# A change to a kernel

A Trainium2 kernel in raw Bass. Each change is traced through the code before it is run; then its result is given, and at the end why.

## The inputs

From the reference program:

~~~python
kernel_name = 'mk_seq_preln_d1_jaxref_r8_34f60e'
_drawn_inputs = setup_inputs
def setup_inputs(seed: int=0):
    np.random.seed(seed)
    _w = jnp.asarray
    def _L0_attn_setup():
        import jax, jax.numpy as jnp
        import numpy as np
        EPS = 1e-05
        NUM_HEADS = 16
        FEATURE_DIM = 16
        CHUNK = 64
        def _phi(x):
            f = x.shape[-1]
            return (x[..., :, None] * x[..., None, :]).reshape(*x.shape[:-1], f * f)
        key = jax.random.key(seed)
        ks = jax.random.split(key, 5)
        b, l, d = (4, 256, 128)
        h, f = (NUM_HEADS, FEATURE_DIM)
        hd = d // h
        scale = 0.02
        return {'hidden_states': jax.random.normal(ks[0], (b, l, d), jnp.float32), 'Wq': jax.random.normal(ks[1], (d, h * f), jnp.float32) * scale, 'Wk': jax.random.normal(ks[2], (d, h * f), jnp.float32) * scale, 'Wv': jax.random.normal(ks[3], (d, h * hd), jnp.float32) * scale, 'Wo': jax.random.normal(ks[4], (h * hd, d), jnp.float32) * scale}
    _L0_attn_in = _L0_attn_setup()
    def _L0_ffn_setup():
        import jax, jax.numpy as jnp
        import numpy as np
        B, S, D, E, K = (4, 256, 128, 8, 2)
        H = 4 * D
        key = jax.random.key(seed)
        ks = jax.random.split(key, 4)
        sc = lambda n: 1.0 / np.sqrt(n)
        return {'x': jax.random.normal(ks[0], (B, S, D), jnp.float32), 'gate_w': jax.random.normal(ks[1], (D, E), jnp.float32) * sc(D), 'gate_b': jnp.zeros((E,), jnp.float32), 'w1': jax.random.normal(ks[2], (E, D, H), jnp.float32) * sc(D), 'b1': jnp.zeros((E, H), jnp.float32), 'w2': jax.random.normal(ks[3], (E, H, D), jnp.float32) * sc(H), 'b2': jnp.zeros((E, D), jnp.float32)}
    _L0_ffn_in = _L0_ffn_setup()
    _d = {'L0_attn_hidden_states': _L0_attn_in['hidden_states'], 'L0_attn_Wq': _L0_attn_in['Wq'], 'L0_attn_Wk': _L0_attn_in['Wk'], 'L0_attn_Wv': _L0_attn_in['Wv'], 'L0_attn_Wo': _L0_attn_in['Wo'], 'L0_ffn_gate_w': _L0_ffn_in['gate_w'], 'L0_ffn_gate_b': _L0_ffn_in['gate_b'], 'L0_ffn_w1': _L0_ffn_in['w1'], 'L0_ffn_b1': _L0_ffn_in['b1'], 'L0_ffn_w2': _L0_ffn_in['w2'], 'L0_ffn_b2': _L0_ffn_in['b2']}
    _x0 = _d['L0_attn_hidden_states']
    _d['L0_attn_hidden_states'] = jax.random.normal(jax.random.fold_in(jax.random.key(seed), 1), (16, 256, 128), dtype=_x0.dtype)
    del _x0
    return _d
def setup_inputs(seed=0):
    import zlib
    import numpy as np
    out = dict(_drawn_inputs(seed))
    spreads = {'L0_ffn_gate_b': (0.0, 0.1), 'L0_ffn_b1': (0.0, 0.1), 'L0_ffn_b2': (0.0, 0.1)}
    factors = {}
    for name, (base, spread) in spreads.items():
        noise = np.random.default_rng([zlib.crc32(name.encode()), seed]).standard_normal(out[name].shape)
        drawn = base * np.exp(spread * noise) if base else spread * noise
        out[name] = jnp.asarray(drawn.astype(out[name].dtype))
    for name, factor in factors.items():
        out[name] = (out[name] * factor).astype(out[name].dtype)
    return out
~~~

## The kernel

This version passes the check below. Parts that the changes do not touch are left out, as marked.

~~~python
import math
import numpy as np
import concourse.bass as bass
from concourse import mybir
from contextlib import ExitStack
def after(engine, semaphore, count):
    if not (isinstance(count, int) and count <= 0):
        engine.wait_ge(semaphore, count)
def attention_moe_kernel(nc, x, Wq, Wk, Wv, Wo, gate_w, gate_b, w1, b1, w2, b2, out):
    fp32 = mybir.dt.float32
    bf16 = mybir.dt.bfloat16
    i32 = mybir.dt.int32
# ... lines 13 to 15 left out
    NB, L, D = x.shape
    P = 128
    NTK = L // P
    H, F, HD = 16, 16, 8
    E, _, FF = w1.shape
    FC = FF // P
# ... lines 22 to 26 left out
    HG = P // F
    NG = H // HG
    GROUPS = 4
    GH = H // GROUPS
    STRIP = 32
    SUB = 16
    SW = L + P
    PAIR = 2
    NP = NB // PAIR
    PT = PAIR * NTK
    DE = D + E
# ... lines 38 to 49 left out
    WIDE = WORDS * PACK
# ... lines 51 to 53 left out
    with ctx:
        def sb(name, shape, dt=fp32):
            return ctx.enter_context(nc.sbuf_tensor(name, shape, dt))
        def sem(name):
            return ctx.enter_context(nc.semaphore(name))
        wq_sb = sb("wq_sb", [P, H * F])
        wk_sb = sb("wk_sb", [P, H * F])
        wv_sb = sb("wv_sb", [P, DE])
        wo_sb = sb("wo_sb", [P, DE])
        woT = sb("woT", [P, D])
        gw_sb = sb("gw_sb", [P, E])
# ... lines 65 to 71 left out
        centre = sb("centre", [P, P])
        before = sb("before", [P, P], bf16)
        ones = sb("ones", [P, P], bf16)
        minus_half = sb("minus_half", [P, PAIR, NTK])
        parity_i = sb("parity_i", [P, 1], i32)
        parity = sb("parity", [P, 2])
        number1_i = sb("number1_i", [P, E], i32)
        number1 = sb("number1", [P, E])
        ties = sb("ties", [P, E, E])
        base = sb("base", [P, E])
        pad_rows = sb("pad_rows", [P, PADDED, ROWW])
        tile_i = sb("tile_i", [1, WIDE], i32)
        tile_no = sb("tile_no", [1, WIDE])
        tile_row = sb("tile_row", [1, WIDE])
        upto = sb("upto", [1, E, E])
# ... lines 87 to 93 left out
        xn = [sb(f"xn{i}", [P, NTK, D]) for i in range(2)]
        xnT = [sb(f"xnT{i}", [P, L]) for i in range(2)]
        q_sb = [sb(f"q_sb{i}", [P, NG * L]) for i in range(2)]
        k_sb = [[sb(f"k_sb{i}{r}", [P, NG * L]) for r in range(2)] for i in range(2)]
        v_ext = [sb(f"v_ext{i}", [P, NTK, 2, H // 2, STRIP]) for i in range(2)]
        scores = [sb(f"scores{g}", [P, GH, 3, P]) for g in range(GROUPS)]
        u_sb = sb("u_sb", [P, L // STRIP, NG, 2, SUB])
        den = sb("den", [P, NG * L // STRIP, 2])
        rden = sb("rden", [P, NG * L // STRIP, 2])
        o_sb = sb("o_sb", [P, L // STRIP, NG, 2, HD])
        oT = sb("oT", [P, L])
# ... lines 105 to 135 left out
        step_b = sb("step_b", [1, E])
        tile_row_b = sb("tile_row_b", [1, WIDE])
        xr = [sb(f"xr{i}", [P, ROWW]) for i in range(XR)]
        xw = [sb(f"xw{i}", [P, D]) for i in range(2)]
        xwT = [sb(f"xwT{i}", [P, P]) for i in range(XWT)]
        hT = [sb(f"hT{i}", [P, FF]) for i in range(2)]
        y_sb = [sb(f"y_sb{i}", [P, D]) for i in range(Y)]
        sc = ctx.enter_context(nc.psum_tensor("sc", [P, GH, 512], fp32))
# ... lines 144 to 149 stand in the diff
        wk_in = sem("wk_in")
        wq_in = sem("wq_in")
        wo_in = sem("wo_in")
        wv_in = sem("wv_in")
        gate_in = sem("gate_in")
        bias_in = sem("bias_in")
        moe_w = sem("moe_w")
        pads_in = [sem(f"pads_in{i}") for i in range(REGION // (PADDED * P) + 1)]
        pool_const = sem("pool_const")
        pool_step = sem("pool_step")
        dve_const = sem("dve_const")
        gate_step = sem("gate_step")
        gate_made = sem("gate_made")
# ... lines 163 to 170 left out
        q_done = sem("q_done")
        k_done = sem("k_done")
        half_q = sem("half_q")
        half_k = sem("half_k")
        half_q_ready = sem("half_q_ready")
        half_k_ready = [sem(f"half_k_ready{r}") for r in range(2)]
        q_ready = sem("q_ready")
        k_ready = [sem(f"k_ready{r}") for r in range(2)]
# ... lines 179 to 222 left out
        CORE, LATE, TAIL, LOGITS, CHOICE, SEND = 1, 2, 3, 4, 5, 6
# ... lines 224 to 226 left out
        def pair_of(p, lag):
            return (p - lag) // PAIR if 0 <= p - lag < NB and (p - lag) % PAIR == 0 else None
        def ln1_count(b):
            return b + 1 if b < PAIR else b // PAIR + PAIR
        def of_pair(t, k):
            return t[:, PAIR * k:PAIR * k + PAIR]
# ... lines 233 to 243 left out
            if t >= 0:
                engine.wait_ge(y_out[t % Y], 16 * (t // Y + 1))
        block = ctx.enter_context(nc.Block(no_gpsimd_drain=True))
        @block.sync
        def _(sp):
            def load_x(b):
                sp.dma_start(rows[:, b, :, 0:D], x[b].rearrange("(j p) d -> p j d", p=P)).then_inc(x_in[b], 16)
# ... lines 251 to 258 stand in the diff
            sp.dma_start(gb_sb[:, :], gate_b.partition_broadcast(P)).then_inc(bias_in, 16)
            for b in range(6, NB):
                load_x(b)
            sp.dma_start(w2_sb[:, :].rearrange("p (e c n) -> p e c n", e=E, c=FC),
                         w2.rearrange("e (c f) n -> f e c n", c=FC)).then_inc(moe_w, 16)
            sp.dma_start(b1_rows[:, :], b1.rearrange("e (c f) -> (e c) f", f=P)).then_inc(moe_w, 16)
            sp.dma_start(b2_sb[:, :], b2.rearrange("e n -> (e n)").partition_broadcast(P)).then_inc(moe_w, 16)
            sp.wait_ge(pool_const, 1)
            regions = region[0:E * REGION, :].rearrange("(e r) w -> e r w", e=E)
            for i in range(REGION // (PADDED * P)):
                lo = PADDED * P * i
                sp.dma_start(regions[:, lo:lo + PADDED * P, :].rearrange("e (p k) w -> p e (k w)", p=P),
                             pad_rows[:, :, :].rearrange("p k w -> p (k w)").unsqueeze(1)
                             .broadcast_to([P, E, PADDED * ROWW])).then_inc(pads_in[i], 16)
            sp.dma_start(region[E * REGION:E * REGION + P, :], pad_rows[:, 0, :]).then_inc(pads_in[-1], 16)
            def load_w1(t, e):
                after(sp, up_done, t - W1 + 1)
                sp.dma_start(w1_t[t % W1][:, :], w1[bass.ds(e, 1)].rearrange("e d n -> d (e n)")
                             ).then_inc(w1_in[t % W1], 16)
            def load_rows(t, row):
                written(sp, t - XR)
                sp.dma_start(xr[t % XR][:, :], region[bass.ds(row, P), :]).then_inc(xr_in[t % XR], 16)
            e = experts(sp, 0)
            row = loaded(sp, row_i[0][0:1, 0:WAVE], E * REGION)
            for t in range(4):
                load_w1(t, e[t])
            sp.wait_ge(rows_out[0], 16 * EARLY * PT)
# ... lines 286 to 291 left out
            e = e + experts(sp, 1)
            LEAD, SOME = 4, 4
            def places(t):
                t -= WAVE
                return loaded(sp, row_i[1][0:1, t:min(t + SOME, TILES - WAVE)], E * REGION)
            row = row + places(WAVE)
            for padded in pads_in:
                sp.wait_ge(padded, 16)
            sp.wait_ge(rows_out[1], 16 * (NP - EARLY) * PT)
# ... lines 301 to 303 left out
                        row = row + places(n)
                    load_rows(n, row[n])
                    if n == WAVE:
                        load_w1(t, e[t])
                if t > WAVE:
                    load_w1(t, e[t])
            for t in range(TILES - Y, TILES):
# ... lines 311 to 330 stand in the diff
                nc.scalar.activation(scores[g][:, :, :, :].rearrange("p c a t -> p c (a t)"), sc[:, :, 0:SW],
                                     ACT.Square, scale=Q_SCALE).then_inc(squared, 1)
            def exponent(k):
                act.wait_ge(shifted_ready, k + 1)
                after(act, onehot_ready, k)
                nc.scalar.activation(expo[:, :, :], shifted[:, :, :], ACT.Exp).then_inc(expo_ready, 1)
            def copy_xnT(b):
                act.wait_ge(tn_done, b + 1)
                after(act, v_done, b - 1)
                nc.scalar.copy(xnT[b % 2][:, :], p6[:, 0:L]).then_inc(xnT_ready, 1)
            def copy_q(b):
                act.wait_ge(q_done, b + 1)
                after(act, scored, GROUPS * (b - 1))
                nc.scalar.copy(q_sb[b % 2][:, :], p6[:, :]).then_inc(q_ready, 1)
            def part_k(b):
                act.wait_ge(k_done, b + 1)
                after(act, scored, GROUPS * (b - 1))
                nc.scalar.activation(k_sb[b % 2][0][:, :], p5[:, :], ACT.Copy, scale=parity[:, 0:1]).then_inc(k_ready[0], 1)
            def place_v(b):
                act.wait_ge(v_done, b + 1)
                after(act, av_done, GROUPS * (b - 1))
                for r in range(2):
                    ins = nc.scalar.copy(
                        v_ext[b % 2][:, :, r, :, SUB * r:SUB * r + HD],
                        projected[:, :, 0:D].rearrange("p j (x r d) -> p j x r d", r=2, d=HD)[:, :, :, r, :])
# ... lines 356 to 403 stand in the diff
            def copy_xwT(t):
                act.wait_ge(xwt_done, t + 1)
                after(act, up_done, t - XWT + 1)
                nc.scalar.copy(xwT[t % XWT][:, :], xw_bank[:, 0:P]).then_inc(xwT_ready, 1)
            def normalise(t):
                act.wait_ge(xr_in[t % XR], 16 * (t // XR + 1))
                after(act, xwt_done, t - 1)
                nc.scalar.activation(xw[t % 2][:, :], xr[t % XR][:, 0:D], ACT.Identity, bias=xr[t % XR][:, MEAN:MEAN + 1],
                                     scale=xr[t % XR][:, FACTOR:FACTOR + 1]).then_inc(xw_ready, 1)
            def relu_low(t, e):
                act.wait_ge(up_done, t + 1)
                after(act, down_done, t - 1)
# ... lines 416 to 420 left out
            nc.scalar.copy(b1_sb[:, :], xw_bank[:, 0:E * FC]).then_inc(b1_ready, 1)
# ... lines 422 to 439 left out
        def _(pool):
            nc.gpsimd.memset(ident[:, :], 0.0)
            nc.gpsimd.memset(before[:, :], 1.0)
            nc.gpsimd.memset(ones[:, :], 1.0)
            nc.gpsimd.memset(minus_half[:, :, :], -0.5)
            nc.gpsimd.memset(ties[:, :, :], -TINY)
            nc.gpsimd.memset(base[:, :], -float(REGION))
            nc.gpsimd.iota(parity_i[:, :], pattern=[[0, 1]], base=0, channel_multiplier=1).then_inc(pool_step, 1)
            pool.wait_ge(pool_step, 1)
            nc.gpsimd.affine_select(out=ident[:, :], in_=ident[:, :], compare_op=ALU.not_equal, fill=1.0,
                                    base=0, pattern=[[-1, P]], channel_multiplier=1).then_inc(pool_step, 1)
            nc.gpsimd.affine_select(out=before[:, :], in_=before[:, :], compare_op=ALU.is_gt, fill=0.0,
                                    base=0, pattern=[[1, P]], channel_multiplier=-1)
            nc.gpsimd.affine_select(out=ties[:, :, :], in_=ties[:, :, :], compare_op=ALU.is_gt, fill=TINY,
                                    base=0, pattern=[[1, E], [-1, E]], channel_multiplier=0)
            nc.gpsimd.iota(number1_i[:, :], pattern=[[1, E]], base=1, channel_multiplier=0)
            nc.gpsimd.iota(tile_i[:, :], pattern=[[1, WIDE]], base=0, channel_multiplier=0).then_inc(pool_step, 1)
            pool.wait_ge(pool_step, 3)
            nc.gpsimd.tensor_copy(number1[:, :], number1_i[:, :])
            nc.gpsimd.tensor_copy(tile_no[:, :], tile_i[:, :])
            def mask(b, g):
                pool.wait_ge(squared, GROUPS * b + g + 1)
                nc.gpsimd.affine_select(out=scores[g][:, :, 0:2, :], in_=scores[g][:, :, 0:2, :],
                                        compare_op=ALU.is_ge, fill=0.0, base=0,
                                        pattern=[[0, GH], [0, 2], [1, P]], channel_multiplier=-1).then_inc(masked, 1)
            def norm1_root(n, at):
                pool.wait_ge(ln1_stats, n)
                nc.gpsimd.tensor_scalar_add(ve1[:, at, :], mv1[:, at, :, 1], LN_EPS).then_inc(ln1_var, 1)
                pool.wait_ge(ln1_var, n)
                nc.gpsimd.tensor_tensor(rstd1[:, at, :], ve1[:, at, :], minus_half[:, 0:at.stop - at.start, :],
                                        ALU.pow).then_inc(ln1_rstd, 1)
            def norm2_root(k):
                pool.wait_ge(ln2_stats, PAIR * k + PAIR)
# ... lines 473 to 477 left out
            def scatter(b):
                pool.wait_ge(slots_ready, b // PAIR + 1)
                if b % PAIR == 0:
                    reach = [min(-(-PT * P * k // (PADDED * P)), REGION // (PADDED * P)) for k in (b // PAIR, b // PAIR + 1)]
                    for i in range(*reach):
                        pool.wait_ge(pads_in[i], 16)
                for j in range(NTK):
                    nc.gpsimd.indirect_dma_start(
                        out=region, out_offset=bass.IndirectOffsetOnAxis(ap=slot_i[:, b, j:j + 1], axis=0),
                        in_=rows[:, b, j, :], in_offset=None).then_inc(rows_out[b // (PAIR * EARLY)], 16)
            nc.gpsimd.memset(pad_rows[:, :, :], 0.0)
            nc.gpsimd.iota(rows[:, :, :, IDCOL].bitcast(i32), pattern=[[L, NB], [P, NTK]], base=0,
                           channel_multiplier=1).then_inc(pool_step, 1)
            pool.wait_ge(pool_step, 4)
            nc.gpsimd.memset(pad_rows[:, :, IDCOL].bitcast(i32), NOWHERE).then_inc(pool_const, 1)
            for b in range(PAIR):
                norm1_root(b + 1, slice(b, b + 1))
# ... lines 495 to 499 left out
                    in_=y_sb[t % Y][:, :], in_offset=None,
                    bounds_check=TOK - 1, oob_is_err=False).then_inc(y_out[t % Y], 16)
            for p in PERIODS:
                core, send, roots1, logits = of(p, CORE), of(p, SEND), pair_of(p, -3), pair_of(p, LOGITS)
                if p == NB:
                    scatter(send)
                if core is not None:
# ... lines 507 to 513 stand in the diff
                if logits is not None:
# ... lines 515 to 520 stand in the diff
                    mask(core, 3)
            norm2_root(NP - 1)
            scatter(NB - 4)
            scatter(NB - 3)
            for t in range(TILES):
                if t == 6:
                    scatter(NB - 2)
                    scatter(NB - 1)
                send_result(t)
        @block.vector
        def _(dve):
            def norm1_stats(batches, n):
                for b in batches:
                    dve.wait_ge(x_in[b], 16)
                    for j in range(NTK):
                        ins = nc.vector.bn_stats(stats1[:, b, j, :], rows[:, b, j, 0:D])
                ins.then_inc(ln1_step, 1)
                dve.wait_ge(ln1_step, n)
                for b in batches:
                    for j in range(NTK):
                        ins = nc.vector.bn_aggr(mv1[:, b, j, :], stats1[:, b, j, :])
                ins.then_inc(ln1_stats, 1)
            def norm1_apply(b):
                dve.wait_ge(ln1_rstd, ln1_count(b))
                after(dve, tn_done, b - 1)
                for j in range(NTK):
                    ins = nc.vector.tensor_scalar(xn[b % 2][:, j, :], rows[:, b, j, 0:D], mv1[:, b, j, 0:1],
                                                  rstd1[:, b, j:j + 1], ALU.subtract, ALU.mult)
                ins.then_inc(xn_ready, 1)
                nc.vector.tensor_tensor(std1[:, b, :], ve1[:, b, :], rstd1[:, b, :], ALU.mult)
            dve.wait_ge(pool_step, 1)
            nc.vector.tensor_single_scalar(parity_i[:, :], parity_i[:, :], F, op=ALU.bitwise_and).then_inc(dve_const, 1)
            dve.wait_ge(dve_const, 1)
            nc.vector.tensor_scalar(parity[:, 0:1], parity_i[:, :], 0.0, None, ALU.is_equal)
            nc.vector.tensor_scalar(parity[:, 1:2], parity_i[:, :], 0.0, None, ALU.is_gt)
            for k in range(PACK):
                nc.vector.memset(powers[:, k:k + 1], float(E ** k))
# ... lines 558 to 586 stand in the diff
                                        std1[:, b, :].unsqueeze(2).broadcast_to([P, NTK, E]),
                                        ALU.mult).then_inc(raw_ready, 1)
            def spread(b):
                dve.wait_ge(av_done, GROUPS * (b + 1))
                nc.vector.transpose(u_sb[:, :, :, :, :].rearrange("p n g r w -> p g n (r w)"),
                                    av[:, :].rearrange("p (g n w) -> p g n w", g=NG, w=STRIP)).then_inc(u_ready, 1)
            def divide(b):
                dve.wait_ge(u_ready, b + 1)
                heads = u_sb[:, :, :, :, :].rearrange("p n g r w -> p (n g) r w")
                nc.vector.tensor_scalar_add(den[:, :, :], heads[:, :, :, HD], ATT_EPS).then_inc(den_step, 1)
# ... lines 597 to 599 left out
                nc.vector.tensor_tensor(o_sb[:, :, :, :, :].rearrange("p n g r d -> p (n g) r d"), heads[:, :, :, 0:HD],
                                        rden[:, :, :].unsqueeze(3).broadcast_to([P, NG * L // STRIP, 2, HD]),
                                        ALU.mult).then_inc(den_step, 1)
                dve.wait_ge(den_step, 3 * b + 3)
                after(dve, wo_done, b)
                nc.vector.transpose(oT[:, :], o_sb[:, :, :, :, :].rearrange("p n g r d -> p (n g r d)")).then_inc(oT_ready, 1)
            def residual(b):
                dve.wait_ge(wo_done, b + 1)
                nc.vector.tensor_tensor(rows[:, b, :, 0:D], projected[:, :, 0:D], rows[:, b, :, 0:D], ALU.add)
                dve.wait_ge(raw_ready, b + 1)
                nc.vector.tensor_tensor(raw[:, b, :, :], projected[:, :, D:DE], raw_x[:, b, :, :],
                                        ALU.add).then_inc(x2_ready, 1)
            def norm2_stats(b):
                dve.wait_ge(x2_ready, b + 1)
                for j in range(NTK):
                    ins = nc.vector.bn_stats(stats2[:, b, j, :], rows[:, b, j, 0:D])
# ... lines 616 to 620 left out
            def wide(ap):
                return ap.unsqueeze(2).broadcast_to([P, PT, E])
            def shared(ap):
                return ap.unsqueeze(1).broadcast_to([P, PT, E])
# ... lines 625 to 627 left out
            def route_logits(k):
# ... lines 629 to 631 left out
                then(1, nc.vector.tensor_tensor(scaled[:, :, :], of_pair(raw, k).rearrange("p b j e -> p (b j) e"),
                                                wide(flat(of_pair(rstd2, k))), ALU.mult))
                then(2, nc.vector.tensor_tensor(logit[:, :, :], scaled[:, :, :], shared(gb_sb[:, :]), ALU.add))
                then(3, nc.vector.reduce_max(top[:, :], logit[:, :, :], AX.X))
                after(dve, expo_ready, k)
                nc.vector.tensor_tensor(shifted[:, :, :], logit[:, :, :], wide(top[:, :]),
                                        ALU.subtract).then_inc(shifted_ready, 1)
            def route_ahead(k):
                def then(n, ins):
                    logits_then(k, n, ins)
                then(4, nc.vector.tensor_tensor(gap[:, :, :, :], logit[:, :, :].unsqueeze(2).broadcast_to([P, PT, E, E]),
                                                logit[:, :, :].unsqueeze(3).broadcast_to([P, PT, E, E]), ALU.subtract))
                then(5, nc.vector.tensor_tensor(ahead[:, :, :, :], gap[:, :, :, :],
                                                ties[:, :, :].unsqueeze(1).broadcast_to([P, PT, E, E]), ALU.is_ge))
            def route_best(k):
# ... lines 647 to 649 left out
                then(7, nc.vector.scalar_tensor_tensor(out=best[:, :, :], in0=rank[:, :, :], scalar=1.5,
                                                       in1=shared(number1[:, :]), op0=ALU.is_lt, op1=ALU.mult))
# ... lines 652 to 688 left out
            def route_rows(k):
# ... lines 690 to 697 left out
                nc.vector.scalar_tensor_tensor(out=flat(of_pair(slot_i, k)), in0=chosen[:, :], scalar=float(REGION),
                                               in1=taken[:, 1, :], op0=ALU.mult, op1=ALU.add).then_inc(slots_ready, 1)
# ... lines 700 to 704 left out
            def table_parts(bank):
                at, parts = 0, []
# ... lines 707 to 712 left out
            def over_tiles(ap):
                return ap.unsqueeze(1).broadcast_to([1, WIDE, E])
            def whole(lacking):
                return (P - 1 if lacking else 0) / P - 0.5 + 0.5 / P
            def first_counts(parts):
                ntile, step = parts[0:2]
                dve.wait_ge(counts_read, EARLY)
                dve.wait_ge(q_ready, NB)
                tabled(nc.vector.tensor_scalar(ntile_i[:, :], base[0:1, :], 1.0 / P, REGION / P + whole(False),
                                               ALU.mult, ALU.add))
                tabled(nc.vector.tensor_copy(ntile, ntile_i[:, :]))
                nc.vector.tensor_scalar(step, ntile, -float(P), float(REGION), ALU.mult, ALU.add)
            def second_counts(parts):
                ntile, step = parts[0:2]
                dve.wait_ge(counts_read, NP)
                tabled(nc.vector.scalar_tensor_tensor(out=ntile_i[:, :], in0=base[0:1, :], scalar=1.0 / P,
                                                      in1=less[:, :], op0=ALU.mult, op1=ALU.add))
                tabled(nc.vector.tensor_copy(ntile, ntile_i[:, :]))
                nc.vector.scalar_tensor_tensor(out=step, in0=ntile, scalar=-float(P), in1=step_b[:, :],
                                               op0=ALU.mult, op1=ALU.add)
            def tiles_before(parts):
                ntile, step, cum = parts[0:3]
                tabled(nc.vector.tensor_tensor(below[:, :, :], upto[:, :, :],
                                               ntile.unsqueeze(1).broadcast_to([1, E, E]), ALU.mult))
                tabled(nc.vector.reduce_sum(cum, below[:, :, :], AX.X))
            def tiles_passed(parts):
                step, cum, tile_e, skipped = parts[1], parts[2], parts[4], parts[5]
                tabled(nc.vector.tensor_tensor(passed[:, :, :], tile_no[:, :].unsqueeze(2).broadcast_to([1, WIDE, E]),
                                               over_tiles(cum), ALU.is_ge))
                nc.vector.reduce_sum(tile_e, passed[:, :, :], AX.X)
                tabled(nc.vector.tensor_tensor(skipped, passed[:, :, :], over_tiles(step), ALU.mult))
            def tiles_packed(parts):
                tile_e, skipped, skip, weighted = parts[4:8]
                nc.vector.reduce_sum(skip, skipped, AX.X)
                tabled(nc.vector.scalar_tensor_tensor(
                    out=weighted, in0=tile_e.rearrange("p (n k) -> p n k", n=WORDS), scalar=float(E - 1),
                    in1=powers[:, :].unsqueeze(1).broadcast_to([1, WORDS, PACK]), op0=ALU.min, op1=ALU.mult))
            def table_done(parts, w, at):
                skip, weighted, packed, t_row = parts[6:10]
                nc.vector.reduce_sum(packed, weighted, AX.X)
                tabled(nc.vector.tensor_tensor(t_row, skip, at[:, :], ALU.add))
                nc.vector.tensor_scalar(row_i[w][:, :], t_row, float(E * REGION), None, ALU.min)
                nc.vector.tensor_copy(expert_i[w][:, :], packed).then_inc(table_ready[w], 1)
            def first_left(parts):
                cum, had, first_b, more = parts[2], parts[3], parts[4][:, 0:1], parts[6][:, 0:E]
                rest = REGION / P + whole(True)
                tabled(nc.vector.tensor_scalar(upto_w[:, 1:E + 1], cum, float(WAVE), None, ALU.min))
                tabled(nc.vector.scalar_tensor_tensor(out=had[:, 0:E], in0=cum, scalar=float(WAVE), in1=upto_w[:, 0:E],
                                                      op0=ALU.min, op1=ALU.subtract))
                nc.vector.memset(had[:, E:E + 1], 0.0)
                nc.vector.tensor_scalar(first_b, had[:, 0:1], float(P), None, ALU.mult)
                tabled(nc.vector.tensor_scalar(less[:, :], had[:, 0:E], -1.0, rest, ALU.mult, ALU.add))
                tabled(nc.vector.tensor_tensor(more, had[:, 1:E + 1], less[:, :], ALU.add))
                nc.vector.tensor_scalar(step_b[:, :], more, float(P), REGION - P * rest, ALU.mult, ALU.add)
                nc.vector.tensor_tensor(tile_row_b[:, :], tile_row[:, :], first_b.broadcast_to([1, WIDE]),
                                        ALU.add).then_inc(left_ready, 1)
            first, second = table_parts(p6), table_parts(p7)
            for p in PERIODS:
                if p == NB:
                    first_counts(first)
                    tiles_before(first)
                    tiles_passed(first)
                    tiles_packed(first)
                    table_done(first, 0, tile_row)
# ... lines 777 to 787 stand in the diff
                if tail is not None:
                    residual(tail)
                    norm2_stats(tail)
                if choice is not None:
                    route_sum(choice)
                    route_score(choice)
# ... lines 794 to 799 stand in the diff
                if p == NB:
                    first_left(first)
                if new is not None and new > 0:
                    part_k(new)
                    gate_x(new)
                if choice is not None:
                    route_place(choice)
                    route_taken(choice)
                    route_rows(choice)
                if logits is not None:
# ... lines 810 to 814 left out
            def relu_high(t, e):
                dve.wait_ge(up_done, t + 1)
                after(dve, down_done, t - 1)
                for c in range(FC // 2, FC):
                    at = (c - FC // 2) * P
                    ins = nc.vector.tensor_scalar(hT[t % 2][:, c * P:(c + 1) * P], up_bank[t % 2][1][:, at:at + P],
                                                  b1_sb[:, bass.ds(e * FC + c, 1)], 0.0, ALU.add, ALU.max)
                ins.then_inc(hT_high, 1)
            def begin_y(t, e):
                written(dve, t - Y)
                nc.vector.tensor_tensor(y_sb[t % Y][:, :], xr[t % XR][:, 0:D], b2_sb[:, bass.ds(e * D, D)],
                                        ALU.add).then_inc(y_begun, 1)
            def end_y(t):
                dve.wait_ge(down_done, t + 1)
                dve.wait_ge(y_begun, t + 1)
                nc.vector.tensor_tensor(y_sb[t % Y][:, :], down_bank[t % 2][:, 0:D], y_sb[t % Y][:, :],
# ... lines 831 to 882 left out
        def _(pe):
            def mm(o, l, r, start=True, stop=True):
                return nc.tensor.matmul(o, lhsT=l, rhs=r, start=start, stop=stop)
            def transpose(o, i):
                return nc.tensor.transpose(o, i, ident[:, :])
            def score_group(b, g):
                if b == 0 and g == 0:
                    pe.wait_ge(half_q_ready, 1)
                if b == 0 and g < 2:
                    pe.wait_ge(half_k_ready[g], 1)
                if g == (2 if b == 0 else 0):
                    pe.wait_ge(q_ready, b + 1)
                if b == 0 and g >= 2 or b > 0 and g < 2:
                    pe.wait_ge(k_ready[g % 2], b + 1)
                after(pe, squared, GROUPS * b + g)
                q, k, at = q_sb[b % 2], k_sb[b % 2][g % 2], (g // 2) * L
                for c in range(GH):
                    strip = slice(STRIP * c, STRIP * (c + 1))
                    mm(sc[:, c, P:SW], k[strip, at:at + P], q[strip, at:at + L])
                for c in range(GH):
                    strip = slice(STRIP * c, STRIP * (c + 1))
                    last = mm(sc[:, c, 0:P], k[strip, at + P:at + L], q[strip, at + P:at + L])
                last.then_inc(scored, 1)
            def weigh(b, g):
                gg, r = g // 2, g % 2
                pe.wait_ge(masked, GROUPS * b + g + 1)
# ... lines 909 to 916 stand in the diff
                       scores[g][:, c, 1:3, :], start=r == 0, stop=False)
                for c in range(GH):
                    last = mm(av[STRIP * c:STRIP * (c + 1), half + P:half + L], v[:, 1, r, GH * gg + c, :],
                              scores[g][:, c, 0, :], start=False, stop=r == 1)
# ... lines 921 to 927 stand in the diff
            def project_q(b):
                pe.wait_ge(xnT_ready, b + 1)
                for g in range(NG):
                    last = mm(p6[:, g * L:(g + 1) * L], wq_sb[:, g * P:(g + 1) * P], xnT[b % 2][:, :])
                last.then_inc(q_done, 1)
            def project_k(b):
                after(pe, k_ready[1], b)
# ... lines 935 to 945 stand in the diff
            def project_o(b):
                pe.wait_ge(oT_ready, b + 1)
                after(pe, x2_ready, b)
                after(pe, raw_ready, min(b + 3, NB))
                after(pe, counts_read, min((b + LATE - CHOICE) // PAIR, NP - 3) + 1)
                if b == 0:
                    pe.wait_ge(gate_made, 3)
                for j in range(NTK):
                    last = mm(projected[:, j, :], oT[:, j * P:(j + 1) * P], wo_sb[:, :])
                last.then_inc(wo_done, 1)
            def prefix(k):
                pe.wait_ge(onehot_ready, k + 1)
                pe.wait_ge(x2_ready, min(PAIR * k + CHOICE - TAIL + 1, NB) if k < NP - 2 else NB)
                mm(counted, before[:, :], onehot[:, PT:2 * PT + 1, :], stop=False)
                for n in range(1, PT + 1):
                    last = mm(counted, ones[:, :], onehot[:, PT - n:2 * PT + 1 - n, :], start=False, stop=n == PT)
# ... lines 962 to 1000 stand in the diff
                if core is None:
                    continue
                if core == 0:
                    first_period()
                    continue
                score_group(core, 0)
                if tail is not None:
                    project_o(tail)
                if new is not None and new > 0:
                    project_q(new)
                score_group(core, 1)
                if late is not None:
                    weigh(late, 2)
                    weigh(late, 3)
                score_group(core, 2)
                if new is not None and new > 0:
                    project_k(new)
                if choice is not None:
                    prefix(choice)
                if new is not None and new > 0:
                    project_v(new)
                if nxt is not None and nxt > 0:
                    transpose_xn(nxt)
                score_group(core, 3)
                weigh(core, 0)
                weigh(core, 1)
            def transpose_xw(t):
                pe.wait_ge(xw_ready, t + 1)
                after(pe, xwT_ready, t)
                transpose(xw_bank[:, 0:P], xw[t % 2][:, :]).then_inc(xwt_done, 1)
            def go_up(t):
# ... lines 1032 to 1035 left out
                after(pe, hT_low, t - 1)
                after(pe, hT_high, t - 1)
                for c in range(FC):
                    at = (c % (FC // 2)) * P
                    last = mm(up_bank[t % 2][c // (FC // 2)][:, at:at + P], w1_t[t % W1][:, c * P:(c + 1) * P],
                              xwT[t % XWT][:, :])
                last.then_inc(up_done, 1)
            def go_down(t, e):
                pe.wait_ge(hT_low, t + 1)
                pe.wait_ge(hT_high, t + 1)
                after(pe, y_ready, t - 1)
                if t == 0:
                    pe.wait_ge(u_ready, NB)
                if t == 1:
                    pe.wait_ge(k_ready[1], NB)
                for c in range(FC):
                    last = mm(down_bank[t % 2][:, 0:D], hT[t % 2][:, c * P:(c + 1) * P],
                              w2_sb[:, bass.ds(e * (FC * D) + c * D, D)], start=c == 0, stop=c == FC - 1)
                last.then_inc(down_done, 1)
# ... lines 1055 to 1097 left out
~~~

## The check

Each version is built for the chip and then run in the instruction-level simulator with its race detector on. The run must end, and the outputs must be finite and agree with the reference within bounds. A version can fail by a data race, a semaphore race, a deadlock, NaN or inf, wrong values, a read of memory that it has not written, or a refusal by the build. The simulator fills memory that was never written with NaN and refuses most reads of bytes that still belong to an earlier tile.

## Change 1, to the kernel above

~~~diff
--- before.py
+++ after.py
@@ -144,6 +144,9 @@
         av, p5, p6, p7 = [ctx.enter_context(nc.psum_tensor(n, [P, 512], fp32)) for n in ("av", "p5", "p6", "p7")]
         projected = p7[:, 0:NTK * DE].rearrange("p (j d) -> p j d", j=NTK)
         counted = p7[:, NTK * DE:NTK * DE + (PT + 1) * E]
+        first_k = [p5[:, 0:L], av[:, 0:L]]
+        first_q = [p6[:, 0:L], av[:, L:2 * L]]
+        turned, centred, gated = p7[:, 0:D], p7[:, D:DE], p7[:, DE:DE + E]
         up_bank = [[sc[:, 0, :], sc[:, 1, :]], [sc[:, 2, :], sc[:, 3, :]]]
         xw_bank = p6[:, :]
         down_bank = [av[:, :], p5[:, :]]
@@ -251,8 +254,13 @@
             load_x(0)
             sp.dma_start(gw_sb[:, :], gate_w).then_inc(gate_in, 16)
             sp.dma_start(wk_sb[:, :], Wk).then_inc(wk_in, 16)
+            sp.dma_start(wq_sb[:, :], Wq).then_inc(wq_in, 16)
             load_x(1)
-            sp.dma_start(wq_sb[:, :], Wq).then_inc(wq_in, 16)
+            by_half = Wo.rearrange("(g c x) n -> g c x n", g=NG, x=2 * HD)
+            for c in range(GH):
+                for g in range(NG):
+                    at = STRIP * c + 2 * HD * g
+                    sp.dma_start(wo_sb[at:at + 2 * HD, 0:D], by_half[g, c]).then_inc(wo_in, 16)
             sp.dma_start(wv_sb[:, 0:D], Wv).then_inc(wv_in, 16)
             for b in range(2, 6):
                 load_x(b)
@@ -311,20 +319,15 @@
                 written(sp, t)
         @block.scalar
         def _(act):
-            by_half = Wo.rearrange("(g c x) n -> g c x n", g=NG, x=2 * HD)
-            for c in range(GH):
-                for g in range(NG):
-                    at = STRIP * c + 2 * HD * g
-                    act.dma_start(wo_sb[at:at + 2 * HD, 0:D], by_half[g, c]).then_inc(wo_in, 16)
             def copy_gate():
                 act.wait_ge(gate_step, 1)
-                nc.scalar.copy(wv_sb[:, D:DE], av[:, 0:E]).then_inc(gate_made, 1)
+                nc.scalar.copy(wv_sb[:, D:DE], centred).then_inc(gate_made, 1)
             def copy_woT():
                 act.wait_ge(gate_step, 2)
-                nc.scalar.copy(woT[:, :], p7[:, 0:D]).then_inc(gate_made, 1)
+                nc.scalar.copy(woT[:, :], turned).then_inc(gate_made, 1)
             def copy_gated_output():
                 act.wait_ge(gate_step, 3)
-                nc.scalar.copy(wo_sb[:, D:DE], av[:, E:2 * E]).then_inc(gate_made, 1)
+                nc.scalar.copy(wo_sb[:, D:DE], gated).then_inc(gate_made, 1)
             def square(b, g):
                 act.wait_ge(scored, GROUPS * b + g + 1)
                 after(act, av_done, GROUPS * (b - 1) + g + 1)
@@ -356,48 +359,48 @@
                 ins.then_inc(v_ready, 1)
             def half_keys(h, done, ready):
                 act.wait_ge(done, 1)
-                nc.scalar.activation(k_sb[0][0][:, h * L:(h + 1) * L], p5[:, h * L:(h + 1) * L], ACT.Copy,
+                nc.scalar.activation(k_sb[0][0][:, h * L:(h + 1) * L], first_k[h], ACT.Copy,
                                      scale=parity[:, 0:1]).then_inc(ready, 1)
-            def half_queries(h, done, ready):
-                act.wait_ge(done, 1)
-                nc.scalar.copy(q_sb[0][:, h * L:(h + 1) * L], p6[:, h * L:(h + 1) * L]).then_inc(ready, 1)
+            copy_gate()
             copy_xnT(0)
-            copy_gate()
+            copy_woT()
             act.wait_ge(dve_const, 2)
             half_keys(0, half_k, half_k_ready[0])
-            copy_woT()
-            half_queries(0, half_q, half_q_ready)
             copy_gated_output()
-            act.wait_ge(dve_const, 5)
+            def first_period():
+                square(0, 0)
+                act.wait_ge(q_ready, 1)
+                half_keys(1, k_done, k_ready[0])
+                copy_xnT(1)
+                square(0, 1)
+                act.wait_ge(dve_const, 5)
+                place_v(0)
+                copy_q(1)
+                square(0, 2)
+                part_k(1)
+                place_v(1)
+                square(0, 3)
+                copy_xnT(2)
             for p in PERIODS:
                 new, core, nxt = of(p, 0), of(p, CORE), of(p, -1)
                 choice = pair_of(p, CHOICE)
-                if core is not None:
-                    square(core, 0)
+                if core is None:
+                    continue
+                if core == 0:
+                    first_period()
+                    continue
+                square(core, 0)
                 if choice is not None:
                     exponent(choice)
-                if core == 0:
-                    half_keys(1, k_done, k_ready[0])
-                    half_queries(1, q_done, q_ready)
-                    square(0, 1)
-                    copy_xnT(1)
-                    place_v(0)
-                    square(0, 2)
-                    copy_q(1)
-                elif core is not None:
-                    if new is not None:
-                        copy_q(new)
-                    square(core, 1)
-                    square(core, 2)
-                if new is not None and new > 0:
+                if new is not None:
+                    copy_q(new)
+                square(core, 1)
+                square(core, 2)
+                if new is not None:
                     part_k(new)
-                if new is not None and new > 1:
                     place_v(new)
-                if core is not None:
-                    square(core, 3)
-                if new == 1:
-                    place_v(1)
-                if nxt is not None and nxt > 1:
+                square(core, 3)
+                if nxt is not None:
                     copy_xnT(nxt)
                 if p == NB:
                     exponent(NP - 2)
@@ -507,7 +510,9 @@
                     mask(core, 0)
                 if p == NB:
                     scatter(send + 1)
-                if roots1 is not None and roots1 > 0:
+                if p == 1:
+                    norm1_root(ln1_count(PAIR), slice(PAIR, 2 * PAIR))
+                if roots1 is not None and roots1 > 2:
                     norm1_root(ln1_count(PAIR * roots1), slice(PAIR * roots1, PAIR * roots1 + PAIR))
                 if core is not None:
                     mask(core, 1)
@@ -515,6 +520,8 @@
                     norm2_root(logits)
                 if core is not None:
                     mask(core, 2)
+                if roots1 == 2:
+                    norm1_root(ln1_count(2 * PAIR), slice(2 * PAIR, 3 * PAIR))
                 if send is not None and p < NB:
                     scatter(send)
                 if core is not None:
@@ -558,29 +565,22 @@
             nc.vector.memset(upto_w[:, 0:1], 0.0)
             dve.wait_ge(pool_step, 2)
             nc.vector.tensor_scalar_add(centre[:, :], ident[:, :], -1.0 / D).then_inc(dve_const, 1)
-            for b in range(PAIR):
-                norm1_stats((b,), b + 1)
+            norm1_stats((0,), 1)
             norm1_apply(0)
-            dve.wait_ge(pool_step, 3)
-            nc.vector.tensor_scalar(upto[:, :, :], ties[0:1, :, :].rearrange("p a b -> p b a"), 0.0, None, ALU.is_gt)
-            nc.vector.tensor_scalar(tile_row[:, :], tile_i[:, :], float(P), None, ALU.mult)
+            norm1_stats((1,), 2)
             nc.vector.memset(v_ext[0][:, :, :, :, :], 0.0)
             nc.vector.memset(onehot[:, :, :], 0.0).then_inc(dve_const, 1)
-            nc.vector.memset(v_ext[1][:, :, :, :, :], 0.0).then_inc(dve_const, 1)
-            dve.wait_ge(dve_const, 4)
-            for i in range(2):
-                for r in range(2):
-                    last = nc.vector.memset(v_ext[i][:, :, r, :, SUB * r + HD:SUB * r + HD + 1], 1.0)
-            last.then_inc(dve_const, 1)
-            dve.wait_ge(dve_const, 5)
             def part_k(b):
                 dve.wait_ge(k_ready[0], b + 1)
                 after(dve, scored, GROUPS * (b - 1))
                 nc.vector.tensor_scalar(k_sb[b % 2][1][:, :], p5[:, :], parity[:, 1:2], None, ALU.mult).then_inc(k_ready[1], 1)
             def half_keys(h, taken, ready):
                 dve.wait_ge(taken, 1)
-                nc.vector.tensor_scalar(k_sb[0][1][:, h * L:(h + 1) * L], p5[:, h * L:(h + 1) * L], parity[:, 1:2], None,
+                nc.vector.tensor_scalar(k_sb[0][1][:, h * L:(h + 1) * L], first_k[h], parity[:, 1:2], None,
                                         ALU.mult).then_inc(ready, 1)
+            def half_queries(h, done, ready):
+                dve.wait_ge(done, 1)
+                nc.vector.tensor_copy(q_sb[0][:, h * L:(h + 1) * L], first_q[h]).then_inc(ready, 1)
             def gate_x(b):
                 dve.wait_ge(v_ready, b + 1)
                 nc.vector.tensor_tensor(raw_x[:, b, :, :], projected[:, :, D:DE],
@@ -777,11 +777,21 @@
                 new, late, tail, nxt = of(p, 0), of(p, LATE), of(p, TAIL), of(p, -1)
                 stats, logits, choice = pair_of(p, -4), pair_of(p, LOGITS), pair_of(p, CHOICE)
                 if p == 0:
+                    half_queries(0, half_q, half_q_ready)
                     half_keys(0, half_k_ready[0], half_k_ready[1])
                     norm1_apply(1)
+                    nc.vector.memset(v_ext[1][:, :, :, :, :], 0.0).then_inc(dve_const, 1)
+                    half_queries(1, q_done, q_ready)
+                    dve.wait_ge(dve_const, 4)
+                    for i in range(2):
+                        for r in range(2):
+                            last = nc.vector.memset(v_ext[i][:, :, r, :, SUB * r + HD:SUB * r + HD + 1], 1.0)
+                    last.then_inc(dve_const, 1)
+                    half_keys(1, k_ready[0], k_ready[1])
+                    dve.wait_ge(pool_step, 3)
+                    nc.vector.tensor_scalar(upto[:, :, :], ties[0:1, :, :].rearrange("p a b -> p b a"), 0.0, None, ALU.is_gt)
+                    nc.vector.tensor_scalar(tile_row[:, :], tile_i[:, :], float(P), None, ALU.mult)
                     norm1_stats((2, 3), ln1_count(2))
-                    half_keys(1, k_ready[0], k_ready[1])
-                    norm1_stats((4, 5), ln1_count(4))
                     gate_x(0)
                 if stats is not None and p > 0:
                     norm1_stats((PAIR * stats, PAIR * stats + 1), ln1_count(PAIR * stats))
@@ -794,6 +804,8 @@
                     route_onehot(choice)
                 if nxt is not None and nxt > 1:
                     norm1_apply(nxt)
+                if p == 1:
+                    norm1_stats((4, 5), ln1_count(4))
                 if late is not None:
                     spread(late)
                     divide(late)
@@ -909,8 +921,6 @@
                 if g == 0:
                     pe.wait_ge(v_ready, b + 1)
                     after(pe, u_ready, b)
-                    if b == 0:
-                        pe.wait_ge(gate_made, 3)
                 v, half = v_ext[b % 2], gg * L
                 for c in range(GH):
                     mm(av[STRIP * c:STRIP * (c + 1), half:half + L], v[:, 0, r, GH * gg + c, :],
@@ -921,7 +931,10 @@
                 last.then_inc(av_done, 1)
             def transpose_xn(b):
                 pe.wait_ge(xn_ready, b + 1)
-                after(pe, q_ready, b)
+                if b == 1:
+                    pe.wait_ge(half_q_ready, 1)
+                else:
+                    after(pe, q_ready, b)
                 for j in range(NTK):
                     last = transpose(p6[:, j * P:(j + 1) * P], xn[b % 2][:, j, :])
                 last.then_inc(tn_done, 1)
@@ -935,11 +948,14 @@
                 for g in range(NG):
                     last = mm(p5[:, g * L:(g + 1) * L], wk_sb[:, g * P:(g + 1) * P], xnT[b % 2][:, :])
                 last.then_inc(k_done, 1)
-            def project_half(bank, weight, h, done):
-                mm(bank[:, h * L:(h + 1) * L], weight[:, h * P:(h + 1) * P], xnT[0][:, :]).then_inc(done, 1)
+            def project_half(out, weight, h, done):
+                mm(out, weight[:, h * P:(h + 1) * P], xnT[0][:, :]).then_inc(done, 1)
             def project_v(b):
                 after(pe, x2_ready, b - 2)
                 after(pe, raw_ready, b)
+                if b == 0:
+                    pe.wait_ge(gate_made, 3)
+                    pe.wait_ge(wv_in, 16)
                 for j in range(NTK):
                     last = mm(projected[:, j, :], xnT[b % 2][:, j * P:(j + 1) * P], wv_sb[:, :])
                 last.then_inc(v_done, 1)
@@ -962,39 +978,45 @@
                 last.then_inc(prefix_done, 1)
             def centre_gate():
                 pe.wait_ge(gate_in, 16)
-                mm(av[:, 0:E], centre[:, :], gw_sb[:, :]).then_inc(gate_step, 1)
+                mm(centred, centre[:, :], gw_sb[:, :]).then_inc(gate_step, 1)
+            def turn_output():
                 pe.wait_ge(wo_in, GH * NG * 16)
-                transpose(p7[:, 0:D], wo_sb[:, 0:D]).then_inc(gate_step, 1)
+                pe.wait_ge(gate_made, 1)
+                transpose(turned, wo_sb[:, 0:D]).then_inc(gate_step, 1)
             def gate_output():
                 pe.wait_ge(gate_made, 2)
-                mm(av[:, E:2 * E], woT[:, :], wv_sb[:, D:DE]).then_inc(gate_step, 1)
+                mm(gated, woT[:, :], wv_sb[:, D:DE]).then_inc(gate_step, 1)
+            def stay_busy(n):
+                for _ in range(n):
+                    mm(sc[:, 0, :], ones[:, :], ones[:, :].unsqueeze(1).broadcast_to([P, 4, P]))
+            pe.wait_ge(pool_step, 1)
+            stay_busy(6)
             pe.wait_ge(dve_const, 2)
+            centre_gate()
+            stay_busy(4)
             transpose_xn(0)
-            centre_gate()
+            turn_output()
             pe.wait_ge(wk_in, 16)
             pe.wait_ge(xnT_ready, 1)
-            project_half(p5, wk_sb, 0, half_k)
+            project_half(first_k[0], wk_sb, 0, half_k)
             pe.wait_ge(wq_in, 16)
-            project_half(p6, wq_sb, 0, half_q)
+            project_half(first_q[0], wq_sb, 0, half_q)
             gate_output()
-            pe.wait_ge(half_k_ready[1], 1)
-            project_half(p5, wk_sb, 1, k_done)
             def first_period():
                 score_group(0, 0)
-                pe.wait_ge(half_q_ready, 1)
-                project_half(p6, wq_sb, 1, q_done)
-                pe.wait_ge(wv_in, 16)
+                project_half(first_k[1], wk_sb, 1, k_done)
+                project_half(first_q[1], wq_sb, 1, q_done)
+                transpose_xn(1)
                 project_v(0)
                 score_group(0, 1)
-                transpose_xn(1)
+                project_q(1)
                 score_group(0, 2)
-                project_q(1)
                 project_k(1)
+                project_v(1)
+                transpose_xn(2)
                 score_group(0, 3)
-                project_v(1)
                 weigh(0, 0)
                 weigh(0, 1)
-                transpose_xn(2)
             for p in PERIODS:
                 new, core, late, tail = of(p, 0), of(p, CORE), of(p, LATE), of(p, TAIL)
                 nxt, choice = of(p, -1), pair_of(p, CHOICE)
~~~

### Trace

1. Hunks in diff order.
- PSUM views: `first_k` = p5[0:256], av[0:256]; `first_q` = p6[0:256], av[256:512]; `turned`, `centred`, `gated` = p7 columns 0:128, 128:136, 136:144.
- SP: the Wq load moves up, and the eight Wo loads arrive from ACT's queue (`wo_in`).
- ACT: gate copies read p7; `half_queries` leaves; a new `first_period`; the loop is simplified.
- Pool: the root for batches 2,3 goes at p == 1, batches 4,5 after mask 2, later pairs use `roots1 > 2`.
- DVE prologue: v_ext[1], the ones columns, `upto` and `tile_row` move to p == 0; `half_queries` arrives; stats (4,5) move to p == 1.
- PE: `weigh` loses its `gate_made` wait; `transpose_xn(1)` waits on `half_q_ready`; `project_v(0)` gains `gate_made` 3 and `wv_in`; `stay_busy` writes sc bank 0; `first_period` is reordered.

2. Wo loads: c = 0..3, g = 0..1 gives at = 0,16,32,...,112, each 16 rows, so 128 rows are covered. The increments sum to 128, and `turn_output` waits for `GH * NG * 16` = 128. SP waits for nothing before them.

3. `stay_busy`: is `ones` written? Pool memsets it before the iota that raises `pool_step` to 1, and PE waits for 1. The Trainium skill's GPSIMD page says consecutive Pool instructions are no barrier between cores, but each core runs its share in order and completion needs all eight, so the iota's completion implies the memset. Operands: bf16 by bf16, output 512 fp32 columns, exactly one bank; the moving operand is [128,4,128] with step 0, a readable pattern. `weigh` also pairs a 2-D output with a 3-D moving operand. Nobody reads sc until `scored` 1, by which time PE has overwritten the columns that `square` reads (0:384) with start=True.

4. p7 chain: centre matmul → `gate_step` 1 → `copy_gate` → `gate_made` 1. `turn_output` waits for `gate_made` 1 before it writes the same bank, then `gate_step` 2. `copy_woT` makes 2; `gate_output` waits for 2; `copy_gated_output` makes 3; `project_v(0)` waits for 3. So ACT's reads and PE's writes of p7 alternate. The ACT order is copy_gate, copy_xnT(0), copy_woT, half_keys(0), copy_gated_output; PE's is centre, T(0), turn, half k0, half q0, gate_output. PE asks for nothing that ACT does later. `ident` and `centre` are covered by `dve_const` 2.

5. p6: T(0) is read by ACT (`xnT_ready` 1), then half q0 overwrites it. DVE reads it and raises `half_q_ready`. T(1) waits for that. `project_q(1)` waits for `xnT_ready` 2, and T(2) waits for `q_ready` 2, which is copy_q(1). Could `q_ready` have two racing incrementers? DVE makes 1, and ACT executes `act.wait_ge(q_ready, 1)` before its own increment, so the two are ordered. The total is 1 + 15 = 16 = NB, as `first_counts` needs.

6. av: PE writes columns 0:256 (`k_done` 1), then 256:512 (`q_done` 1). A bank collision is the suspicion, since the PSUM page counts any two engines in one bank and quadrant, reads included. DVE waits for `q_done` 1, after which PE leaves av alone. ACT reads av only after `q_ready` 1, so after DVE's read. DVE's half_keys(1) reads after `k_ready[0]` 1, so after ACT. The next PE write is weigh(0,0), behind score_group(0,3), which waits for `k_ready[1]` 1. That wait replaces the lost ordering; the removed gate wait guarded gate data that no longer lives in av.

7. p5: half k0 is read by ACT, then by DVE (`half_k_ready[1]`). project_k(1) waits for `k_ready[1]` 1, later on DVE's queue. `part_k(1)` on ACT then DVE is chained by `k_ready[0]` 2.

8. Does DVE rely on lost waits of its own? `parity[:, 1:2]` is written before the stats of batch 0, whose `ln1_step` wait follows it. The ones columns follow `dve.wait_ge(dve_const, 4)`, with v_ext[0] and onehot at 3 and v_ext[1] at 4. std1[0] and std1[1] precede that same increment of 4. `upto` needs `pool_step` 3, waited for. place_v(0) waits for `dve_const` 5; place_v(1) follows it.

9. First period, looking for a cycle. ACT: square 0, q_ready 1, half_keys(1), xnT(1), square 1, dve_const 5, place_v(0), copy_q(1), square 2, part_k(1), place_v(1), square 3, xnT(2). PE: score 0, k1, q1, T(1), v(0), score 1, q(1), score 2, k(1), v(1), T(2), score 3, weigh 0, weigh 1. T(1) needs `xn_ready` 2 from norm1_apply(1), which DVE issues before it waits for `q_done`. score 1 needs `squared` 1. v(1) needs `raw_ready` 1, from gate_x(0), behind stats (2,3) and `v_ready` 1; none of these awaits v(1). T(2) needs `xn_ready` 3: DVE at p = 1 waits for `ln1_rstd` 3, and Pool supplies it after mask(0,0), which needs only `squared` 1. DVE's stats (4,5) come before part_k(1), and Pool's root 4 waits for `ln1_stats` 4. Every edge points backwards.

10. xnT reuse: copy_xnT(2) waits for `v_done` 1. v(0) is PE's last reader of xnT[0], because k1 and q1 now precede it. At p = 2, copy_q(2) and part_k(2) wait for `scored` 4, covering q_sb[0] and k_sb[0]. For new = 15 the simplified loop runs copy_q, part_k and place_v as before; with new None it skips them.

11. Root counts: stats use n = 1,2,3,4, then 5 at p = 2 for (6,7). Roots give 1,2, then 3 and 4 at p = 1, then 5 at p = 3 (roots1 = 3). Is the root for batches 2,3 issued twice? In the old loop `roots1` is 1 only at p = -1, and the range of `PERIODS` is left out, as are lines 495 to 499. If the old loop reached p = -1, `roots1 > 2` now drops that issue and p == 1 replaces it. If a hidden line issued it instead, the count would be doubled. The printed guard `roots1 > 0` fits negative periods; the hidden lines are not guessed at.

12. Weighing: no printed line leaves an access unordered. The riskiest new access is the sharing of av by PE, DVE and ACT in the first period, closed by `act.wait_ge(q_ready, 1)` and the chain `k_ready[0]` → `k_ready[1]` → score_group(0,3). The remaining doubt is the hidden root line, which would surface as a data race. The forecast is a pass.

Verdict before the run: it passes the check (chance of passing: 84 in 100).

### Result

The version passed the check. It also gave the right result on a Trainium2 chip.

## Why change 1 passed

A near version failed with a data race:

~~~text
PsumBankConflict: PSUM bank conflict (core 0): DVE READ(av) and the earlier PE WRITE(av) both use PSUM bank 4, partitions 0-31, and nothing orders them: the earlier instruction is PE instruction #27 and engine DVE is only synchronized with PE instructions through #26.
Prior Instruction I-5090 :  PE Matmult out=[dt.float32@av_set:[[512, 128], [1, 256]]] in=[dt.float32@xnT0_set:[[256, 128], [1, 256]], dt.float32@wk_sb_set+128:[[256, 128], [1, 128]]] start_tensor_calc=True stop_tensor_calc=True tile_size=(128, 128) tile_position=(0, 0)  update:S[k_done]++1
[cut]
~~~

From that version to this one:

~~~diff
--- before.py
+++ after.py
@@ -1005,6 +1005,6 @@
             def first_period():
                 score_group(0, 0)
+                project_half(first_k[1], wk_sb, 1, k_done)
                 project_half(first_q[1], wq_sb, 1, q_done)
-                project_half(first_k[1], wk_sb, 1, k_done)
                 transpose_xn(1)
                 project_v(0)
~~~

The place that could most easily break is PSUM tensor `av`. `first_k[1]` is `av[:, 0:L]` and `first_q[1]` is `av[:, L:2 * L]`, so PE writes both halves of one bank while DVE's `half_queries(1, q_done, q_ready)` reads it after waiting only for `q_done`.

In the passing version `project_half(first_k[1], wk_sb, 1, k_done)` stands before `project_half(first_q[1], wq_sb, 1, q_done)`. The skill's TensorE page says matmuls complete in program order, so `q_done` at 1 means both writes are finished.

The near version swaps these two lines. Its message names a PE matmul I-5090 that updates `k_done` and writes `av` from `wk_sb`; it is PE instruction #27, while DVE is synchronized only through #26. #26 is likely the query matmul, and the DVE read is likely `half_queries(1, ...)`. The columns differ, but the bank is the same.

The deciding rule is in the message and on the PSUM page: two engines in one bank and quadrant need an order, whatever the address. ACT's `act.wait_ge(q_ready, 1)`, DVE's wait on `k_ready[0]` and the `k_ready[1]` wait in `score_group(0, 3)` order the later accesses.

The trace in hindsight. The forecast was right. Step 6 decided it: it puts the `k_done` write before the `q_done` write and notes that "after which PE leaves av alone" holds once `q_done` is 1, which is exactly what the near version loses. Step 12 names the sharing of `av` as the riskiest access, though it credits the later waits and leaves out the order of the two matmuls. Step 11 rested on left-out lines, the range of `PERIODS` and the Pool lines before the loop; the pass settles its doubt about a doubled root for batches 2 and 3. The recounted values agree: roots 3 and 4 at p = 1, root 5 at p = 3, and `q_ready` totalling 16.

To carry over. When projections move into two halves of one PSUM bank, check that each reader is ordered, by its own wait or through another engine's, against both matmuls into that bank, not just after the one that writes the columns read.
